# A change to a kernel

A Trainium2 kernel in raw Bass. Each change is traced through the code before it is run; then its result is given, and at the end why.

## The inputs

From the reference program:

~~~python
kernel_name = 'mk_hybrid_d1_jaxref_r8_f259c6'
~~~

The reference program's inputs, by name, type and shape:

~~~text
L0_attn_a_x: float32 [16, 256, 128]
L0_attn_a_head_dim_mask: int32 [128]
L0_attn_a_w_q: float32 [128, 128]
L0_attn_a_w_k: float32 [128, 128]
L0_attn_a_w_v: float32 [128, 128]
L0_attn_a_w_o: float32 [128, 128]
L0_attn_b_attn_W: float32 [128, 384]
L0_attn_b_attn_b: float32 [384]
L0_attn_b_out_W: float32 [128, 128]
L0_attn_b_out_b: float32 [128]
L0_ffn_router_w: float32 [128, 8]
L0_ffn_w1: float32 [8, 128, 512]
L0_ffn_b1: float32 [8, 512]
L0_ffn_w2: float32 [8, 512, 128]
L0_ffn_b2: float32 [8, 128]
L0_ffn_sw1: float32 [128, 512]
L0_ffn_sb1: float32 [512]
L0_ffn_sw2: float32 [512, 128]
L0_ffn_sb2: float32 [128]
~~~

## The kernel

This version passes the check below. Parts that the changes do not touch are left out, as marked.

~~~python
import math
from contextlib import ExitStack
import concourse.bass as bass
from concourse import mybir
ALU = mybir.AluOpType
ACT = mybir.ActivationFunctionType
AX = mybir.AxisListType
F32 = mybir.dt.float32
BF16 = mybir.dt.bfloat16
F32R = mybir.dt.float32r
I32 = mybir.dt.int32
U32 = mybir.dt.uint32
P = 128
SEQS, SEQ, D = 16, 256, 128
T = SEQS * SEQ
NT = T // P
PAIRS = SEQS // 2
# ... lines 18 to 20 left out
CH = 2
# ... lines 22 to 34 left out
MASKED = -1e30
SHARED_SCALE = 0.1
# ... lines 37 to 42 stand in the diff
DISPATCHED = 7
def need(eng, sem, value):
    if value > 0:
        eng.wait_ge(sem, value)
# ... lines 47 to 54 left out
def valid(pair):
    return 0 <= pair < PAIRS
def shifted_group(i, h, g, by):
    q = GRP * h + g + by
    return i + q // (2 * GRP), q // GRP % 2, q % GRP
class Signals:
    pass
def build(nc, x_in, hd_mask, w_q, w_k, w_v, w_o, attn_W, attn_b, out_W, out_b, router_w,
          w1, b1, w2, b2, sw1, sb1, sw2, sb2, out):
    with ExitStack() as ctx:
        def sb(name, shape, dt=F32):
            return ctx.enter_context(nc.sbuf_tensor(name, shape, dt))
        def sem(name):
            return ctx.enter_context(nc.semaphore(name))
# ... lines 69 to 75 stand in the diff
        rev = sb("rev", [P, E])
        neg_half = sb("neg_half", [P, 4])
# ... lines 78 to 98 left out
        r1 = sb("r1", [P, 4]); S_ = sb("S_", [P, 4, E]); t1 = sb("t1", [P, 4, E]); r2 = sb("r2", [P, 4])
        r3 = sb("r3", [P, 4]); t2 = sb("t2", [P, 4, E]); t3 = sb("t3", [P, 4, E]); r4 = sb("r4", [P, 4])
# ... lines 101 to 104 left out
        row_add = sb("row_add", [P, SLOT_TILES])
        zs = sb("zs", [P, NT]); gx = sb("gx", [P, NT, E]); es = sb("es", [P, NT]); den = sb("den", [P, NT])
# ... lines 107 to 118 stand in the diff
            pT = shared_place.enter_context(nc.sbuf_tensor("pT", [P, 2, SEQ], F32))
            gT = shared_place.enter_context(nc.sbuf_tensor("gT", [P, SEQ], F32))
        qks = sb("qks", [P, 2, 2, 2, SEQ], F32R)
        oT = sb("oT", [P, GRP, SEQ])
        on = sb("on", [P, 2, HEADS, HD]); onT = sb("onT", [P, SEQ]); osum = sb("osum", [P, 2, HEADS])
# ... lines 124 to 126 left out
        hT = sb("hT", [P, 2, FT, CH * P])
        w1_s = [sb(f"w1_s{k}", [P, F]) for k in range(2)]
# ... lines 129 to 136 stand in the diff
        S = Signals()
        S.const_pool = sem("const_pool")
        S.const_dve = sem("const_dve")
        S.x_head = sem("x_head")
        S.x_second = sem("x_second")
        S.x_tail = sem("x_tail")
        S.w_in = sem("w_in")
        S.w_moe_in = sem("w_moe_in")
        S.bias_in = sem("bias_in")
        S.bias_tr = sem("bias_tr")
        S.bias_set = sem("bias_set")
        S.w_tr = sem("w_tr")
        S.w_trs = sem("w_trs")
        S.wfold_mm = sem("wfold_mm")
        S.wfold = sem("wfold")
# ... lines 152 to 159 stand in the diff
        S.ln_rstd = sem("ln_rstd")
        S.xn_ready = sem("xn_ready")
        S.xn_tr = sem("xn_tr")
        S.xnT_ready = sem("xnT_ready")
        S.gv_done = sem("gv_done")
        S.gT_ready = sem("gT_ready")
        S.v_ready = sem("v_ready")
        S.scores_done = sem("scores_done")
        S.max_ready = sem("max_ready")
        S.probs_ready = sem("probs_ready")
        S.probs_tr = sem("probs_tr")
        S.pT_ready = sem("pT_ready")
        S.y_done = sem("y_done")
        S.rsum_ready = sem("rsum_ready")
        S.attn_added = sem("attn_added")
        S.ln2_stats = sem("ln2_stats")
        S.ln2_mv = sem("ln2_mv")
        S.ln2_ve = sem("ln2_ve")
        S.ln2_rstd = sem("ln2_rstd")
        S.xn2_ready = sem("xn2_ready")
        S.xn2_tr = sem("xn2_tr")
        S.xn2T_ready = sem("xn2T_ready")
        S.logits_done = sem("logits_done")
        S.lead = sem("lead")
        S.exped = sem("exped")
        S.second = sem("second")
        S.counts_done = sem("counts_done")
        S.placed = sem("placed")
        S.limits = sem("limits")
        S.gated = sem("gated")
        S.slots1 = sem("slots1")
        S.slots2_even = sem("slots2_even")
        S.slots2_odd = sem("slots2_odd")
        S.xg_tr = sem("xg_tr")
        S.row_set = sem("row_set")
        S.xT_hi = sem("xT_hi")
        S.xT_ready = sem("xT_ready")
        S.w1_hi = sem("w1_hi")
        S.sw1_split = sem("sw1_split")
        S.w1_split = sem("w1_split")
        S.bias_added = sem("bias_added")
        S.h_done = sem("h_done")
        S.h_ready = sem("h_ready")
        S.yo_done = sem("yo_done")
        S.yo_ready = sem("yo_ready")
        S.w1_in0 = sem("w1_in0")
        S.w1_in1 = sem("w1_in1")
        S.y_in0 = sem("y_in0")
        S.y_in1 = sem("y_in1")
        S.comb = sem("comb")
        S.y_used = sem("y_used")
        S.tail_scaled = sem("tail_scaled")
        S.tail_half_dve = sem("tail_half_dve")
        S.tail_dve = sem("tail_dve")
        S.stored = sem("stored")
        S.wb_in = sem("wb_in")
        S.init_b = sem("init_b")
        S.tb_done = sem("tb_done")
        S.tb_ready = sem("tb_ready")
        S.qk_done = sem("qk_done")
        S.qk32_ready = sem("qk32_ready")
        S.vb_done = sem("vb_done")
# ... lines 222 to 233 stand in the diff
        S.neg_set = sem("neg_set")
        S.c_done = sem("c_done")
        S.exp_done = sem("exp_done")
        S.aff_done = sem("aff_done")
        S.pv_done = sem("pv_done")
        S.ot_ready = sem("ot_ready")
        S.otr_done = sem("otr_done")
        S.osum_ready = sem("osum_ready")
        S.on_ready = sem("on_ready")
        S.onT_done = sem("onT_done")
        S.onT_ready = sem("onT_ready")
        S.pr_done = sem("pr_done")
        S.xb_added = sem("xb_added")
        S.ob_added = sem("ob_added")
        S.v_set = sem("v_set")
# ... lines 249 to 258 stand in the diff
        def quad_pieces(l, q):
            return max(item_of_piece(l, 2 * q), item_of_piece(l, 2 * q + 1)) + 1
        def yb(w, l):
            if w < 4:
                return bank[(4, 6)[w % 2]]
            return bank[7 - w % 2]
        def counted(bk):
            return bk[:, 256:384].rearrange("p (t k e) -> p t k e", t=4, k=2)
        @block.sync
        def _(sp):
# ... lines 269 to 278 left out
            sp.dma_start(b2_b[:, :, :], b2.unsqueeze(0).broadcast_to([P, E, D])).then_inc(S.w_moe_in, 16)
            sp.dma_start(sb2_b[:, :], sb2.unsqueeze(0).broadcast_to([P, D])).then_inc(S.w_moe_in, 16)
            sp.dma_start(qkv_w[:, :, :, :].rearrange("p h c d -> p (h c d)"), attn_W).then_inc(S.wb_in, 16)
            sp.dma_start(ow[:, :], out_W).then_inc(S.wb_in, 16)
            sp.dma_start(ob_b[:, :], out_b.unsqueeze(0).broadcast_to([P, D])).then_inc(S.wb_in, 16)
# ... lines 284 to 294 left out
            def load(l, c):
# ... lines 296 to 298 left out
                rows = x_slots[CH * P * c:CH * P * (c + 1), :].rearrange("(p j) d -> p (j d)", j=CH)
                sp.dma_start(xg[:, g % RING, :, :].rearrange("p j d -> p (j d)"), rows).then_inc(gat[g % RING], 16)
# ... lines 301 to 315 left out
            def y_load(p, c):
# ... lines 317 to 358 stand in the diff
            weights(E + 1)
            rows_back(0)
            for p in range(2):
                for c in range(2):
                    y_load(p, c)
# ... lines 364 to 367 left out
            for q in range(PAIRS):
                for c in range(2):
                    rows = y_rows[c * T + 512 * q:c * T + 512 * (q + 1), :].rearrange("(t p) d -> p t d", p=P)
                    sp.dma_start(y_all[:, c, 4 * q:4 * q + 4, :], rows).then_inc(y_back[q], 16)
# ... lines 372 to 376 left out
        def _(pool):
            n_const = 0
            def const(ins):
                nonlocal n_const
                n_const += 1
                return ins.then_inc(S.const_pool, 1)
# ... lines 383 to 387 left out
            pool.wait_ge(S.const_pool, 5)
            const(pool.affine_select(out=ident[:, :], in_=ident[:, :], compare_op=ALU.not_equal, fill=1.0,
                                     base=0, pattern=[[-1, P]], channel_multiplier=1))
            const(pool.affine_select(out=before[:, :], in_=before[:, :], compare_op=ALU.is_gt, fill=0.0,
                                     base=0, pattern=[[1, P]], channel_multiplier=-1))
            const(pool.memset(ones_bf[:, :], 1.0))
            const(pool.iota(rev[:, :], [[-1, E]], base=E, channel_multiplier=0, allow_small_or_imprecise_dtypes=True))
            const(pool.memset(base_row[0:2, 0:E], 1.0))
            pool.wait_ge(S.const_pool, 10)
            const(pool.iota(base_row[0:1, 0:E], [[-CAP, E]], base=-CAP, channel_multiplier=0, allow_small_or_imprecise_dtypes=True))
            const(pool.iota(base_row[0:1, E:2 * E], [[CAP, E]], base=0, channel_multiplier=0, allow_small_or_imprecise_dtypes=True))
            const(pool.iota(first_slot[:, :], [[CAP, E]], base=0, channel_multiplier=0, allow_small_or_imprecise_dtypes=True))
            const(pool.iota(end_slot[:, :], [[CAP, E]], base=CAP, channel_multiplier=0, allow_small_or_imprecise_dtypes=True))
# ... lines 401 to 407 stand in the diff
            def rstd_of(q, n):
# ... lines 409 to 433 left out
            def scatter(l, c):
                g = NCH * l + c
                pool.wait_ge(S.yo_ready, item_of_chunk(l, c) + 1)
# ... lines 437 to 443 stand in the diff
                    pool.indirect_dma_start(y_rows, bass.IndirectOffsetOnAxis(ap=row_cur[:, g % ROWS, j:j + 1], axis=0),
# ... lines 445 to 463 left out
            def attn_b_consts():
                pool.wait_ge(S.wb_in, 16 * 4)
# ... lines 466 to 484 stand in the diff
                pool.tensor_tensor(xs, xs, ob_b[:, :].unsqueeze(1).broadcast_to([P, 4, D]), ALU.add).then_inc(S.ob_added, 1)
            def attn_b_pair(i):
                for h in range(2):
                    for g in range(GRP):
                        if h == 1 and g == 2 and valid(i + 2):
                            rstd_of(i + 2, PAIRS + i + 3)
                        t, par, gg = shifted_group(i, h, g, -2)
# ... lines 492 to 520 left out
        def _(pe):
# ... lines 522 to 524 left out
            pe.wait_ge(S.const_pool, N_CONST_POOL)
# ... lines 526 to 532 left out
            pe.matmul(bank[2][:, P:2 * P], wT[:, 2, :], wo_m[:, :], start=True, stop=True).then_inc(S.wfold_mm, 1)
# ... lines 534 to 590 left out
            def counts(n, bk):
                q = n % PAIRS
                pe.wait_ge(S.second, SECOND * (n + 1))
# ... lines 594 to 636 left out
            for i in range(-2, PAIRS):
                attn_a_pair(i)
                if i == -1:
                    pe.wait_ge(S.bias_in, 16 * 5)
                    pe.transpose(R_[:, 0:38], bias_rows[:, :], ident[0:38, 0:38]).then_inc(S.bias_tr, 1)
# ... lines 642 to 656 left out
            def first_mm(l, w):
# ... lines 658 to 669 left out
                if w < 2 and l == 0:
                    if w == 0:
                        pe.wait_ge(S.gT_ready, SEQS)
                        pe.wait_ge(S.v_ready, SEQS)
                    else:
# ... lines 675 to 681 stand in the diff
                        m = pe.matmul(bk[:, (f % 2) * 256:(f % 2) * 256 + 256], wt[:, wp, f * P:(f + 1) * P],
                                      xT_hl[:, w % 2, xp, :], start=(p == 0), stop=(p == 2))
                m.then_inc(S.h_done, 1)
            def second_mm(l, w):
# ... lines 686 to 693 left out
                if w == 0:
                    pe.wait_ge((S.probs_ready, S.ot_ready)[l], (SEQS, 2 * SEQS)[l])
                elif w == 1:
                    pe.wait_ge((S.attn_added, S.xb_added)[l], SEQS)
# ... lines 698 to 704 left out
            def moe(l, start, upto):
                last = PAIRS * (l + 1) - 1
                for w in range(start, upto):
# ... lines 708 to 715 left out
                    if w == start:
                        if l == 0:
                            pe.wait_ge(S.pT_ready, SEQS)
                            counts(last - 1, bank[5])
                        else:
                            pe.wait_ge(S.on_ready, SEQS)
                        r_transpose(last)
                    elif w == start + 2:
# ... lines 724 to 776 stand in the diff
                    need(pe, S.ot_ready, 2 * n + g // 2)
# ... lines 778 to 787 stand in the diff
            def b_transpose(t, par):
# ... lines 789 to 792 left out
                for j in range(2):
                    m = pe.transpose(ZB[:, j * P:(j + 1) * P], xn[:, 2 * par + j, :], ident[:, :])
# ... lines 795 to 822 left out
            def out_project(t, par):
                n = 2 * t + par
                pe.wait_ge(S.onT_ready, n + 1)
                need(pe, S.qk32_ready, min(n + 5, SEQS))
                for qt in range(2):
                    m = pe.matmul(XB[:, qt * P:(qt + 1) * P], onT[:, qt * P:(qt + 1) * P], ow[:, :], start=True, stop=True)
                m.then_inc(S.pr_done, 1)
# ... lines 830 to 853 stand in the diff
                            if valid(i + 1):
# ... lines 855 to 857 left out
                        if g == 2:
                            if valid(i - 1):
                                out_project(i - 1, h)
# ... lines 861 to 863 left out
                                r_transpose(PAIRS + i - 2)
# ... lines 865 to 871 stand in the diff
                            pe.wait_ge(S.vb_ready, 1)
# ... lines 873 to 876 left out
                        t, par, gg = shifted_group(i, h, g, -GRP)
                        if g == 3 and valid(t):
# ... lines 879 to 882 left out
                                    pe.wait_ge(S.lead, LEAD * (PAIRS + i - 2) + 2)
# ... lines 884 to 903 stand in the diff
                pe.wait_ge(S.lead, LEAD * (n - 1) + 2)
# ... lines 905 to 908 left out
                out_project(t, 1)
                counts(n - 1, MB)
# ... lines 911 to 921 left out
        def _(act):
            for dst, src in ((wq, w_q), (wk, w_k), (wv, w_v), (wo, w_o)):
                act.dma_start(dst[:, :], src).then_inc(S.w_in, 16)
# ... lines 925 to 932 left out
            act.activation(wT[:, :, :].rearrange("p a d -> p (a d)"), bank[1][:, 0:3 * P], ACT.Copy).then_inc(S.w_trs, 1)
            RT_, GV_, SC_, PT_, R_ = bank[0], bank[1], bank[3:5], bank[5], bank[7]
            def xnT_copy(n):
# ... lines 936 to 938 left out
                act.activation(xnT[:, n % 2, :], RT_[:, 0:SEQ], ACT.Copy).then_inc(S.xnT_ready, 1)
            def v_copy(n):
                need(act, S.y_done, n - 1)
                act.activation(v_s[:, n % 2, :, :].rearrange("p a d -> p (a d)"), GV_[:, SEQ:2 * SEQ], ACT.Copy).then_inc(S.v_ready, 1)
# ... lines 943 to 950 left out
            def g_copy(n):
                act.wait_ge(S.gv_done, n + 1)
                need(act, S.scores_done, n)
                act.activation(gT[:, :], GV_[:, 0:SEQ], ACT.Copy).then_inc(S.gT_ready, 1)
            def p_copy(n):
                act.wait_ge(S.probs_tr, n + 1)
                need(act, S.y_done, n)
                act.activation(pT[:, :, :].rearrange("p a k -> p (a k)"), PT_[:, :], ACT.Copy).then_inc(S.pT_ready, 1)
            def r_copy(n):
                act.wait_ge(S.xn2_tr, n + 1)
                t = 4 * (n % PAIRS)
                act.activation(xnT_all[:, t * P:(t + 4) * P], R_[:, :], ACT.Copy).then_inc(S.xn2T_ready, 1)
            def gate_exps(n):
                q = n % PAIRS
                act.wait_ge(S.lead, LEAD * n + 2)
                act.activation(G[:, 4 * q:4 * q + 4, :], S_[:, :, :], ACT.Exp).then_inc(S.exped, 1)
# ... lines 967 to 992 left out
            for i in range(-2, PAIRS):
                attn_a_pair(i)
                if i == -1:
                    act.wait_ge(S.bias_tr, 1)
                    act.activation(bias_T[:, :], R_[:, 0:38], ACT.Copy).then_inc(S.bias_set, 1)
# ... lines 998 to 1019 left out
            def scale_tail(q):
                act.wait_ge(y_back[q], 32)
                act.wait_ge(S.gated, GATES * LAYERS)
# ... lines 1023 to 1029 stand in the diff
                need(act, S.otr_done, n)
                act.activation(oT[:, 2 * half:2 * half + 2, :].rearrange("p g t -> p (g t)"), OB[:, :], ACT.Copy).then_inc(S.ot_ready, 1)
            def on_copy(t, par):
# ... lines 1033 to 1035 left out
                act.activation(onT[:, :], XB[:, 0:SEQ], ACT.Copy).then_inc(S.onT_ready, 1)
            def bt_copy(t, par):
# ... lines 1038 to 1040 left out
                act.activation(xnT[:, par, :], ZB[:, 0:SEQ], ACT.Copy).then_inc(S.tb_ready, 1)
            def qk_bias(t, par):
# ... lines 1043 to 1045 left out
                act.activation(qk32[:, 0, :], XB[:, 0:SEQ], ACT.Identity, bias=bq_s[:, 0:1], scale=HD ** -0.5)
                act.activation(qk32[:, 1, :], XB[:, SEQ:2 * SEQ], ACT.Identity, bias=bias_T[:, 37:38]).then_inc(S.qk32_ready, 1)
# ... lines 1048 to 1060 stand in the diff
                need(act, S.pv_done, GRP * (n - 1))
                act.activation(v_ext[:, par, :, :, 0:HD], v_s[:, par, :, :].rearrange("p k (h d) -> p k h d", d=HD), ACT.Copy
                               ).then_inc(S.v_set, 1)
            def attn_b_pair(i):
                for h in range(2):
                    for g in range(GRP):
                        t, par, gg = shifted_group(i, h, g, -GRP)
# ... lines 1068 to 1075 left out
                            qk_bias(i + 1, h)
                        if i == -1 and h == 0 and g == 2:
# ... lines 1078 to 1086 stand in the diff
                        if g == 3 and h == 1 and valid(i - 2):
                            gate_exps(PAIRS + i - 2)
                        t, par, gg = shifted_group(i, h, g, GRP)
                        if g == 3 and valid(t):
# ... lines 1091 to 1097 stand in the diff
                exps_b(t, 1, 3)
                r_copy(n - 1)
# ... lines 1100 to 1112 left out
        def _(dve):
# ... lines 1114 to 1157 left out
            def lead(n, k):
                q, done = n % PAIRS, LEAD * n + k
                if k == 0:
                    dve.wait_ge(S.logits_done, n + 1)
                    dve.tensor_reduce(r1[:, :], logits, AX.X, ALU.max).then_inc(S.lead, 1)
# ... lines 1163 to 1170 left out
                elif k == 3:
                    dve.tensor_reduce(r2[:, :], t1[:, :, :], AX.X, ALU.max).then_inc(S.lead, 1)
                else:
                    dve.tensor_tensor(MK[:, 4 * q:4 * q + 4, E:2 * E], t1[:, :, :], over_e(r2[:, :]), ALU.is_equal).then_inc(S.lead, 1)
            def second(n, k):
                q, done = n % PAIRS, SECOND * n + k
                mk = MK[:, 4 * q:4 * q + 4, :]
                if k == 0:
                    dve.wait_ge(S.exped, n + 1)
                    dve.wait_ge(S.lead, LEAD * (n + 1))
                    dve.scalar_tensor_tensor(out=t2[:, :, :], in0=mk[:, :, E:2 * E], scalar=0.5, in1=G[:, 4 * q:4 * q + 4, :],
                                             op0=ALU.is_lt, op1=ALU.mult).then_inc(S.second, 1)
                    return
                dve.wait_ge(S.second, done)
                if k == 1:
                    dve.tensor_reduce(r3[:, :], t2[:, :, :], AX.X, ALU.max).then_inc(S.second, 1)
                elif k == 2:
                    dve.tensor_tensor(t3[:, :, :], t2[:, :, :], over_e(r3[:, :]), ALU.is_equal).then_inc(S.second, 1)
                elif k == 3:
                    dve.tensor_tensor(t3[:, :, :], t3[:, :, :], rev_b, ALU.mult).then_inc(S.second, 1)
                elif k == 4:
                    dve.tensor_reduce(r4[:, :], t3[:, :, :], AX.X, ALU.max).then_inc(S.second, 1)
                elif k == 5:
                    dve.tensor_tensor(mk[:, :, 0:E], t3[:, :, :], over_e(r4[:, :]), ALU.is_equal).then_inc(S.second, 1)
                elif k == 6:
                    dve.tensor_reduce(cnt[:, :], mk.rearrange("p t e -> p e t"), AX.X, ALU.add).then_inc(S.second, 1)
                else:
                    need(dve, S.counts_done, n)
                    new, old = acc[:, n % 2, :], acc[:, (n + 1) % 2, :]
                    if q == 0:
                        dve.tensor_copy(new, cnt[:, :]).then_inc(S.second, 1)
                    else:
                        dve.tensor_tensor(new, old, cnt[:, :], ALU.add).then_inc(S.second, 1)
            def placed(n, k, bk):
                q, done = n % PAIRS, PLACED * n + k
                rr = RR[:, 4 * q:4 * q + 4, :]
                if k == 0:
                    dve.wait_ge(S.counts_done, n + 1)
                    mk = MK[:, 4 * q:4 * q + 4, :].unsqueeze(2).broadcast_to([P, 4, 2, 2 * E])
                    dve.tensor_tensor(sel[:, :, :, :], mk, counted(bk), ALU.mult).then_inc(S.placed, 1)
                    return
                dve.wait_ge(S.placed, min(done, PLACED * n + 3))
                if k == 1:
                    dve.tensor_reduce(rr.rearrange("p t r -> p (t r)"), sel[:, :, :, :].rearrange("p t k (c e) -> p (t k c) e", c=2),
                                      AX.X, ALU.add).then_inc(S.placed, 1)
                elif k == 2:
                    dve.tensor_scalar(far[:, :, :], rr[:, :, 2:4], float(CAP), FAR, ALU.is_ge, ALU.mult).then_inc(S.placed, 1)
# ... lines 1218 to 1222 left out
            def limits(l, k):
# ... lines 1224 to 1236 left out
                elif k == 3:
                    dve.tensor_tensor(slots(ge1), slots(slot_id), over_s(lim1), ALU.is_ge).then_inc(S.limits, 1)
                elif k == 4:
                    dve.wait_ge(S.limits, done)
                    dve.tensor_tensor(slots(ge2), slots(slot_id), over_s(lim2), ALU.is_ge).then_inc(S.limits, 1)
# ... lines 1242 to 1287 left out
            def maxes(n):
                par = n % 2
                dve.wait_ge(S.scores_done, n + 1)
                dve.tensor_reduce(negmax[:, par, :], SC_[par][:, :].rearrange("p (q k) -> p q k", q=2), AX.X, ALU.max,
                                  negate=True).then_inc(S.max_ready, 1)
# ... lines 1293 to 1371 left out
            for i in range(-2, PAIRS):
                if i == -1:
# ... lines 1374 to 1381 left out
                    dve.tensor_copy(m_vo[:, :], bank[2][:, P:2 * P]).then_inc(S.wfold, 1)
# ... lines 1383 to 1405 left out
            def y_copy(l, w):
                n, p = ITEMS * l + w, piece_of(l, w)
                rows = yb(w, l)[:, 0:CH * P].rearrange("p (a d) -> p a d", a=CH)
# ... lines 1409 to 1484 left out
            def combine(q, c):
# ... lines 1486 to 1490 left out
                for j in range(4):
                    t = 4 * q + j
# ... lines 1493 to 1512 stand in the diff
                                  ALU.subtract).then_inc(S.hilo_done, 1)
            def v_bias(t, par):
# ... lines 1515 to 1517 left out
                dve.tensor_tensor(v_s[:, par, :, :], ZB[:, 0:SEQ].rearrange("p (k d) -> p k d", k=2),
                                  bv_b[:, :, :].rearrange("p h d -> p (h d)").unsqueeze(1).broadcast_to([P, 2, D]),
# ... lines 1520 to 1533 left out
            def add_out(t, par):
# ... lines 1535 to 1538 left out
                dve.tensor_tensor(xs, xs, XB[:, 0:SEQ].rearrange("p (k d) -> p k d", k=2), ALU.add).then_inc(S.xb_added, 1)
# ... lines 1540 to 1546 left out
            def attn_b_pair(i):
                for h in range(2):
# ... lines 1549 to 1556 stand in the diff
                            placed(PAIRS + i - 3, 1, MB)
# ... lines 1558 to 1561 left out
                        if g == 3 and valid(i - 1):
# ... lines 1563 to 1578 stand in the diff
                            placed(PAIRS + i - 3, 3, MB)
                            placed(PAIRS + i - 3, 4, MB)
                        if first:
# ... lines 1582 to 1610 left out
            def attn_b_end():
# ... lines 1612 to 1632 left out
                dve.wait_ge(S.xb_added, SEQS)
# ... lines 1634 to 1669 left out
~~~

## The check

Each version is built for the chip and then run in the instruction-level simulator with its race detector on. The run must end, and the outputs must be finite and agree with the reference within bounds. A version can fail by a data race, a semaphore race, a deadlock, NaN or inf, wrong values, a read of memory that it has not written, or a refusal by the build. The simulator fills memory that was never written with NaN and refuses most reads of bytes that still belong to an earlier tile.

## Change 1, to the kernel above

~~~diff
--- before.py
+++ after.py
@@ -37,6 +37,9 @@
 HEADS, HD = 16, 8
 GRP = HEADS // 4
 LAYERS = 2
+PARTS = 3
+QK_LOADS = 2 * PARTS * GRP
+UNITS = GRP * SEQS
 LEAD, SECOND, PLACED = 5, 8, 5
 LIMITS, GATES = 7, 14
 START = 3
@@ -69,7 +72,8 @@
         x_slots = nc.dram_tensor("x_slots", [E * CAP, XR], F32).ap()
         y_rows = nc.dram_tensor("y_rows", [2 * T, D], F32).ap()
         qk_rows = nc.dram_tensor("qk_rows", [2, P, 2, 2, SEQ], F32).ap()
-        bank = [ctx.enter_context(nc.psum_tensor(f"bank{k}", [P, 512], F32)) for k in range(8)]
+        front_banks = ctx.enter_context(nc.psum_tensor("front_banks", [P, 4, 512], F32))
+        bank = [front_banks[:, k, :] for k in range(4)] + [ctx.enter_context(nc.psum_tensor(f"bank{k}", [P, 512], F32)) for k in range(4, 8)]
         ident = sb("ident", [P, P])
         before = sb("before", [P, P], BF16)
         ones_bf = sb("ones_bf", [P, P], BF16)
@@ -107,12 +111,12 @@
         gk = sb("gk", [P, 2, NT]); gate = sb("gate", [P, 2, NT])
         with ExitStack() as shared_place:
             y_all = shared_place.enter_context(nc.sbuf_tensor("y_all", [P, 2, NT, D], F32))
-        bdk = sb("bdk", [P, 2, GRP, 4, SEQ], F32R)
+        kh = sb("kh", [P, 3, GRP, SEQ], F32R); qh = sb("qh", [P, 3, GRP, SEQ], F32R)
+        v_ext = sb("v_ext", [P, 2, 2, HEADS, 32])
         with ExitStack() as shared_place:
             xg = shared_place.enter_context(nc.sbuf_tensor("xg", [P, RING, CH, XR], F32))
             yo = shared_place.enter_context(nc.sbuf_tensor("yo", [P, RING, CH, D], F32))
-        pt = sb("pt", [P, 2, 3, 512])
-        qc = sb("qc", [P, 2, GRP, SEQ], F32R)
+        pt = sb("pt", [P, 2, 2, 3, 2, P])
         qk32 = sb("qk32", [P, 2, SEQ])
         with ExitStack() as shared_place:
             probs = shared_place.enter_context(nc.sbuf_tensor("probs", [P, 2, 2, SEQ], F32))
@@ -129,8 +133,7 @@
         w2_s = [sb(f"w2_s{k}", [P, FT, D]) for k in range(2)]
         row_cur = sb("row_cur", [P, ROWS, CH], U32)
         yab = sb("yab", [P, 2, 4, D])
-        v_ext = sb("v_ext", [P, 2, 2, HEADS, 32])
-        negp = sb("negp", [P, 2, 2, P])
+        negp = sb("negp", [P, 2, P]); negs = sb("negs", [P, 2, P], F32R)
         cmask = sb("cmask", [P, P], F32R); ident_r = sb("ident_r", [P, P], F32R)
         qkv_w = sb("qkv_w", [P, HEADS, 3, HD]); w3 = sb("w3", [P, 3, HEADS, HD]); ow = sb("ow", [P, D])
         bv_b = sb("bv_b", [P, HEADS, HD]); ob_b = sb("ob_b", [P, D]); bq_s = sb("bq_s", [P, 1])
@@ -152,8 +155,6 @@
         S.zero_set = sem("zero_set")
         S.slots_zeroed = sem("slots_zeroed")
         S.rows_zeroed = sem("rows_zeroed")
-        S.bdk_zeroed = sem("bdk_zeroed")
-        S.bdk_ones = sem("bdk_ones")
         S.ln_stats = sem("ln_stats")
         S.ln_mv = sem("ln_mv")
         S.ln_ve = sem("ln_ve")
@@ -222,12 +223,6 @@
         S.vb_ready = sem("vb_ready")
         S.hilo_hi = sem("hilo_hi")
         S.hilo_done = sem("hilo_done")
-        S.qks_stored0 = sem("qks_stored0")
-        S.qks_stored1 = sem("qks_stored1")
-        S.bdk_in0 = sem("bdk_in0")
-        S.bdk_in1 = sem("bdk_in1")
-        S.qc_in0 = sem("qc_in0")
-        S.qc_in1 = sem("qc_in1")
         S.a_done = sem("a_done")
         S.amax_done = sem("amax_done")
         S.negT_done = sem("negT_done")
@@ -249,10 +244,13 @@
         gat = [sem(f"loaded{k}") for k in range(RING)]
         sca = [sem(f"scattered{k}") for k in range(RING)]
         y_back = [sem(f"y_back{k}") for k in range(PAIRS)]
+        qks_stored = [sem(f"qks_stored{k}") for k in range(2)]
+        qk_in = [sem(f"qk_in{k}") for k in range(3)]
+        neg_in = [sem(f"neg_in{k}") for k in range(4)]
         slots2 = (S.slots2_even, S.slots2_odd)
         x_rows = x_in.rearrange("b (h p) d -> p (b h) d", p=P)
         out_rows = out.rearrange("b (h p) d -> p (b h) d", p=P)
-        N_CONST_POOL = 19
+        N_CONST_POOL = 18
         block = ctx.enter_context(nc.Block())
         TAIL_SCALE = {52: (0, 1), 53: (2, 3), 54: (4, 5), 55: (6, 7)}
         TAIL_STEP = {53: (0, 1), 54: (2, 3), 55: (4, 5)}
@@ -317,42 +315,40 @@
                 need(sp, (S.comb, S.y_used)[c], p)
                 rows = y_rows[c * T + 512 * p:c * T + 512 * (p + 1), :].rearrange("(t q) d -> q t d", q=P)
                 sp.dma_start(yab[:, c, :, :], rows).then_inc(y_in[c], 16)
-            def restack(t, par):
+            def split_heads(t, par):
                 n = 2 * t + par
-                rows_stored, k_in, q_in = ((S.qks_stored0, S.bdk_in0, S.qc_in0), (S.qks_stored1, S.bdk_in1, S.qc_in1))[par]
                 sp.wait_ge(S.hilo_done, n + 1)
-                need(sp, k_in, 16 * 12 * t)
-                need(sp, q_in, 48 * t)
-                sp.dma_start(qk_rows[par], qks[:, par, :, :, :].bitcast(F32)).then_inc(rows_stored, 16)
-                sp.wait_ge(rows_stored, 16 * t + 16)
-                need(sp, S.c_done, 3 * GRP * (n - 1))
+                need(sp, qk_in[(n - 2) % 3], 16 * QK_LOADS * ((n - 2) // 3 + 1))
+                sp.dma_start(qk_rows[par], qks[:, par, :, :, :].bitcast(F32)).then_inc(qks_stored[par], 16)
+                sp.wait_ge(qks_stored[par], 16 * t + 16)
+                need(sp, S.c_done, 2 * GRP * (n - 2))
                 rows = qk_rows[par].rearrange("(g r) a b t -> r g a b t", g=GRP)
-                for part, half in enumerate((0, 1, 0)):
-                    for j in range(4):
-                        r = HD * j
-                        sp.dma_start(bdk[32 * part + r:32 * part + r + HD, par, :, j, :].bitcast(F32), rows[r:r + HD, :, half, 1, :]
-                                     ).then_inc(k_in, 16)
-                for part, half in enumerate((0, 0, 1)):
-                    sp.dma_start(qc[32 * part:32 * part + 32, par, :, :].bitcast(F32), rows[:, :, half, 0, :]).then_inc(q_in, 16)
+                for dst, which, halves in ((kh, 1, (0, 1, 0)), (qh, 0, (0, 0, 1))):
+                    for part, half in enumerate(halves):
+                        for j in range(4):
+                            r = 32 * j + HD * part
+                            sp.dma_start(dst[r:r + HD, n % 3, :, :].bitcast(F32), rows[HD * j:HD * j + HD, :, half, which, :]
+                                         ).then_inc(qk_in[n % 3], 16)
+            def neg_rows(t, par, g):
+                n, U = 2 * t + par, 2 * GRP * t + GRP * par + g
+                sp.wait_ge(S.neg_set, U + 1)
+                need(sp, S.c_done, 2 * (U - 3))
+                for c in range(2):
+                    sp.dma_start(qh[8 * PARTS:P:32, n % 3, g, c * P:c * P + P].bitcast(F32), negs[c:P:32, g % 2, :].bitcast(F32)).then_inc(neg_in[U % 4], 16)
             def attn_b_pair(i):
                 for h in range(2):
-                    if valid(i + 3):
-                        y_load(i + 3, h)
-                    if valid(i + 1):
-                        restack(i + 1, h)
+                    for g in range(GRP):
+                        if valid(i):
+                            neg_rows(i, h, g)
+                        if g == 1 and valid(i + 3):
+                            y_load(i + 3, h)
+                        if g == 2 and valid(i + 1):
+                            split_heads(i + 1, h)
             weights(0)
             weights(1)
             sp.dma_start(y_rows.rearrange("(p a r) d -> p a (r d)", p=P, a=8), zeros[:, 0:8 * D].unsqueeze(1).broadcast_to([P, 8, 8 * D])
                          ).then_inc(S.rows_zeroed, 16)
             sp.wait_ge(S.rows_zeroed, 16)
-            sp.dma_start(bdk[:, :, :, :, :].bitcast(F32).rearrange("p a g j t -> p (a g j t)"), y_rows.rearrange("(p r) d -> p (r d)", p=P)
-                         ).then_inc(S.bdk_zeroed, 16)
-            sp.wait_ge(S.bdk_zeroed, 16)
-            sp.wait_ge(S.const_pool, N_CONST_POOL)
-            for par in range(2):
-                for j in range(4):
-                    r = 96 + HD * j
-                    sp.dma_start(bdk[r:r + 1, par, :, j, :].bitcast(F32), oT[0:1, :, :]).then_inc(S.bdk_ones, 16)
             sp.wait_ge(S.slots_zeroed, 16)
             chunk_loads(0)
             weights(E)
@@ -401,7 +397,6 @@
             const(pool.iota(slot_id[:, :], [[CH * P, NCH], [1, CH]], base=0, channel_multiplier=CH, allow_small_or_imprecise_dtypes=True))
             const(pool.iota(xr[:, :, D:D + 1], [[P, NT], [0, 1]], base=0, channel_multiplier=1, allow_small_or_imprecise_dtypes=True))
             const(pool.memset(xr[:, :, D + 1:XR], 0.0))
-            const(pool.memset(oT[0:1, :, :], 1.0))
             const(pool.affine_select(out=cmask[:, :], in_=cmask[:, :], compare_op=ALU.is_ge, fill=MASKED,
                                      base=0, pattern=[[-1, P]], channel_multiplier=1))
             assert n_const == N_CONST_POOL, n_const
@@ -437,7 +432,7 @@
                 pool.wait_ge(S.row_set, g + 1)
                 if c == 0:
                     if l == 0:
-                        pool.wait_ge(S.bdk_zeroed, 16)
+                        pool.wait_ge(S.rows_zeroed, 16)
                     else:
                         pool.wait_ge(S.y_used, PAIRS)
                 for j in range(CH):
@@ -466,19 +461,18 @@
                 for c in range(3):
                     pool.tensor_copy(w3[:, c, :, :], qkv_w[:, :, c, :])
                 pool.tensor_copy(ident_r[:, :], ident[:, :])
-                pool.memset(negp[:, :, :, :], 0.0)
+                pool.memset(kh[:, :, :, :].bitcast(F32), 1.0)
+                pool.memset(negp[:, :, :], 0.0)
                 pool.memset(v_ext[:, :, :, :, 0:HD], 0.0)
                 pool.memset(v_ext[:, :, :, :, HD + 1:32], 0.0)
                 pool.memset(v_ext[:, :, :, :, HD:HD + 1], 1.0).then_inc(S.init_b, 1)
             def causal(t, par, g):
                 U = 2 * GRP * t + GRP * par + g
-                pool.wait_ge(S.exp_done, 3 * U + 3)
-                first = pt[:, g % 2, 0:2, :].rearrange("p u (j q) -> p (u j) q", j=2)[:, :, 0:P]
-                second = pt[:, g % 2, 2, :].rearrange("p (j q) -> p j q", j=4)
-                for blk in (first, second):
-                    a = pool.affine_select(out=blk, in_=blk, compare_op=ALU.is_ge, fill=0.0, base=0,
-                                           pattern=[[0, 4], [1, P]], channel_multiplier=-1)
-                a.then_inc(S.aff_done, 1)
+                for k in range(2):
+                    pool.wait_ge(S.exp_done, 2 * U + k + 1)
+                    blk = pt[:, g % 2, 1 - k, 0:2, :, :].rearrange("p c j q -> p (c j) q")
+                    pool.affine_select(out=blk, in_=blk, compare_op=ALU.is_ge, fill=0.0, base=0,
+                                       pattern=[[0, 4], [1, P]], channel_multiplier=-1).then_inc(S.aff_done, 1)
             def add_ob(i):
                 pool.wait_ge(S.xn_ready, PAIRS + i + 1)
                 xs = x[:, 4 * i:4 * i + 4, :]
@@ -675,7 +669,7 @@
                         pe.wait_ge(S.placed, PLACED * (PAIRS - 3) + 1)
                         pe.wait_ge(S.probs_ready, SEQS - 1)
                 if w < 2 and l == 1:
-                    pe.wait_ge((S.amax_done, S.exp_done)[w], 3 * GRP * SEQS)
+                    pe.wait_ge(S.exp_done, 2 * UNITS - w)
                 for f in range(FT):
                     bk = HB[2 * (w % 2) + f // 2]
                     for p, (wp, xp) in enumerate(((1, 0), (0, 1), (0, 0))):
@@ -724,53 +718,52 @@
                         counts(last, bank[5])
                     if c == -1:
                         x_tr(l, 0)
-            AB, CB, OB, MB, XB, ZB = bank[0:2], bank[2:4], bank[4], bank[5], bank[6], bank[7]
-            def pass1(t, par, g, k):
-                U = 2 * GRP * t + GRP * par + g
-                if k == 0:
-                    if g == 0:
-                        pe.wait_ge((S.qc_in0, S.qc_in1)[par], 48 * t + 48)
-                        pe.wait_ge((S.bdk_in0, S.bdk_in1)[par], 16 * 12 * (t + 1))
-                        if U == 0:
-                            pe.wait_ge(S.bdk_ones, 16 * 8)
-                bk, qt = AB[(g + k) % 2], min(k, 1)
-                need(pe, S.amax_done, 3 * U + k - 1)
-                q = qc[0:96, par, g, qt * P:qt * P + P]
-                if k == 0:
-                    pe.matmul(bk[:, :], q, bdk[0:96, par, g, :, 0:P], start=True, stop=False)
-                    m = pe.matmul(bk[:, :], ident_r[:, :], cmask[:, :].unsqueeze(1).broadcast_to([P, 4, P]),
-                                  start=False, stop=True)
-                else:
-                    pe.matmul(bk[:, :], q, bdk[0:96, par, g, 2 * k - 2:2 * k, :], start=True, stop=False)
-                    m = pe.matmul(bk[:, :].rearrange("p (j k) -> p j k", j=2)[:, :, P:SEQ], ident_r[:, :],
-                                  cmask[:, :].unsqueeze(1).broadcast_to([P, 2, P]), start=False, stop=True)
-                m.then_inc(S.a_done, 1)
+            OB, MB, XB, ZB = bank[4:8]
+            def scores(t1, p1, g1, t2, p2, g2, k):
+                U1, U2 = 2 * GRP * t1 + GRP * p1 + g1, 2 * GRP * t2 + GRP * p2 + g2
+                n1, n2 = 2 * t1 + p1, 2 * t2 + p2
+                first, second = (2 * k, 2 * k + 1), (2 - 2 * k, 3 - 2 * k)
+                if valid(t1):
+                    if g1 == 0 and k == 0:
+                        pe.wait_ge(qk_in[n1 % 3], 16 * QK_LOADS * (n1 // 3 + 1))
+                    need(pe, S.exp_done, 2 * (U1 - 3) + k)
+                if valid(t2):
+                    if k == 0:
+                        pe.wait_ge(neg_in[U2 % 4], 32 * (U2 // 4 + 1))
+                    pe.wait_ge(S.amax_done, min(2 * (U2 + 3) + k, 2 * UNITS))
+                for wide in (True, False):
+                    if valid(t1):
+                        for j in first:
+                            q = qh[32 * j:32 * j + 8 * PARTS, n1 % 3, g1, :]
+                            keys = kh[32 * j:32 * j + 8 * PARTS, n1 % 3, g1, :]
+                            if wide:
+                                pe.matmul(bank[j][:, P:3 * P], q[:, P:SEQ], keys, start=True, stop=False)
+                            else:
+                                pe.matmul(bank[j][:, 0:P], q[:, 0:P], keys[:, 0:P], start=False, stop=False)
+                    if valid(t2):
+                        for j in second:
+                            q = qh[32 * j:32 * j + 8 * PARTS + 1, n2 % 3, g2, :]
+                            keys = kh[32 * j:32 * j + 8 * PARTS + 1, n2 % 3, g2, :]
+                            if wide:
+                                m = pe.matmul(bank[j][:, P:3 * P], keys[:, 0:P], q, start=True, stop=True)
+                            else:
+                                m = pe.matmul(bank[j][:, 0:P], keys[:, P:SEQ], q[:, P:SEQ], start=True, stop=True)
+                if valid(t2):
+                    m.then_inc(S.c_done, 1)
+                if valid(t1):
+                    for j in first:
+                        m = pe.matmul(bank[j][:, 0:3 * P].rearrange("p (c k) -> p c k", c=3)[:, 0:3:2, :], ident_r[:, :],
+                                      cmask[:, :].unsqueeze(1).broadcast_to([P, 2, P]), start=False, stop=True)
+                    m.then_inc(S.a_done, 1)
             def neg_transpose(t, par, g):
                 U = 2 * GRP * t + GRP * par + g
-                pe.wait_ge(S.amax_done, 3 * U + 3)
+                pe.wait_ge(S.amax_done, 2 * U + 2)
                 need(pe, S.neg_set, U)
-                for qt in range(2):
-                    m = pe.transpose(MB[:, qt * P:qt * P + P], negp[:, g % 2, qt, :], ident[:, :])
-                m.then_inc(S.negT_done, 1)
-            def pass2(t, par, g, k):
-                U = 2 * GRP * t + GRP * par + g
-                if k == 0:
-                    pe.wait_ge(S.neg_set, U + 1)
-                bk = CB[(g + k) % 2]
-                need(pe, S.exp_done, 3 * U + k - 1)
-                if k < 2:
-                    for j in range(2):
-                        m = pe.matmul(bk[:, j * SEQ:j * SEQ + SEQ], bdk[:, par, g, 2 * k + j, 0:P], qc[:, par, g, :],
-                                      start=True, stop=True)
-                else:
-                    for j in range(4):
-                        m = pe.matmul(bk[:, j * P:j * P + P], bdk[:, par, g, j, P:SEQ], qc[:, par, g, P:SEQ],
-                                      start=True, stop=True)
-                m.then_inc(S.c_done, 1)
+                pe.transpose(MB[:, 0:P], negp[:, g % 2, :], ident[:, :]).then_inc(S.negT_done, 1)
             def values(t, par, g):
                 n = 2 * t + par
                 U = GRP * n + g
-                pe.wait_ge(S.aff_done, U + 1)
+                pe.wait_ge(S.aff_done, 2 * U + 2)
                 if g == 0:
                     pe.wait_ge(S.v_set, n + 1)
                 if g % 2 == 0:
@@ -778,10 +771,7 @@
                 c0 = (g % 2) * SEQ
                 for kt in range(2):
                     for j in range(4):
-                        if kt == 0:
-                            rhs = pt[:, g % 2, j // 2, (j % 2) * SEQ:(j % 2) * SEQ + SEQ]
-                        else:
-                            rhs = pt[:, g % 2, 2, j * P:j * P + P]
+                        rhs = pt[:, g % 2, j // 2, 0, j % 2, :] if kt else pt[:, g % 2, j // 2, 1:3, j % 2, :]
                         m = pe.matmul(OB[32 * j:32 * j + 32, c0 + kt * P:c0 + SEQ], v_ext[:, par, kt, 4 * g + j, :], rhs,
                                       start=(kt == 0), stop=(kt == 1))
                 m.then_inc(S.pv_done, 1)
@@ -830,24 +820,15 @@
             def attn_b_pair(i):
                 for h in range(2):
                     for g in range(GRP):
-                        g1, g2, g3 = (shifted_group(i, h, g, -k) for k in (1, 2, 3))
+                        ahead, behind, g3 = (shifted_group(i, h, g, k) for k in (1, -2, -3))
+                        scores(*ahead, *behind, 0)
                         if valid(i):
-                            pass1(i, h, g, 0)
-                        if valid(g1[0]):
                             if g == 3 and h == 0 and valid(i - 3):
                                 pe.wait_ge(S.placed, PLACED * (PAIRS + i - 3) + 1)
-                            neg_transpose(*g1)
-                        if valid(i):
-                            pass1(i, h, g, 1)
-                        if valid(g2[0]):
-                            pass2(*g2, 0)
-                            pass2(*g2, 1)
-                        if valid(i):
-                            pass1(i, h, g, 2)
+                            neg_transpose(i, h, g)
                         if valid(g3[0]):
                             values(*g3)
-                        if valid(g2[0]):
-                            pass2(*g2, 2)
+                        scores(*ahead, *behind, 1)
                         if g == 0:
                             if valid(i - 1):
                                 on_transpose(i - 1, h)
@@ -865,7 +846,7 @@
                             if valid(i - 2) and h == 1:
                                 r_logits(PAIRS + i - 2)
                             if valid(i - 3) and h == 0:
-                                pe.wait_ge(S.neg_set, min(2 * GRP * i + g, GRP * SEQS))
+                                pe.wait_ge(S.neg_set, min(2 * GRP * i + g + 1, UNITS))
                                 counts(PAIRS + i - 3, MB)
                         if i == -1 and h == 0 and g == 2:
                             first_mm(0, ITEMS - 1)
@@ -884,20 +865,17 @@
                             o_back(t, par)
             def attn_b_end():
                 t, n = PAIRS - 1, 2 * PAIRS - 1
-                neg_transpose(t, 1, 3)
-                pass2(t, 1, 2, 0)
-                pass2(t, 1, 2, 1)
+                scores(PAIRS, 0, 1, t, 1, 2, 0)
                 values(t, 1, 1)
-                pass2(t, 1, 2, 2)
+                scores(PAIRS, 0, 1, t, 1, 2, 1)
                 on_transpose(t, 0)
-                pass2(t, 1, 3, 0)
-                pass2(t, 1, 3, 1)
+                scores(PAIRS, 0, 2, t, 1, 3, 0)
                 values(t, 1, 2)
-                pass2(t, 1, 3, 2)
+                scores(PAIRS, 0, 2, t, 1, 3, 1)
                 r_transpose(n - 1)
                 counts(n - 2, MB)
+                out_project(t, 0)
                 first_mm(1, 0)
-                out_project(t, 0)
                 r_logits(n - 1)
                 values(t, 1, 3)
                 first_mm(1, 1)
@@ -1023,7 +1001,7 @@
                 for t in range(4 * q, 4 * q + 4):
                     a = act.activation(y_all[:, 1, t, :], y_all[:, 1, t, :], ACT.Copy, scale=gate[:, 1, t:t + 1])
                 a.then_inc(S.tail_scaled, 1)
-            AB, CB, OB, MB, XB, ZB = bank[0:2], bank[2:4], bank[4], bank[5], bank[6], bank[7]
+            OB, MB, XB, ZB = bank[4:8]
             def o_copy(t, par, half):
                 n = 2 * t + par
                 act.wait_ge(S.pv_done, GRP * n + 2 * half + 2)
@@ -1048,13 +1026,17 @@
             def neg_copy(t, par, g):
                 U = 2 * GRP * t + GRP * par + g
                 act.wait_ge(S.negT_done, U + 1)
-                act.activation(qc[96:P, par, g, :], MB[96:P, 0:SEQ], ACT.Copy).then_inc(S.neg_set, 1)
+                need(act, neg_in[(U - 2) % 4], 32 * ((U - 2) // 4 + 1))
+                act.activation(negs[:, g % 2, :], MB[:, 0:P], ACT.Copy).then_inc(S.neg_set, 1)
             def exps_b(t, par, g):
                 U = 2 * GRP * t + GRP * par + g
                 need(act, S.pv_done, U - 1)
-                for k in range(3):
-                    act.wait_ge(S.c_done, 3 * U + k + 1)
-                    act.activation(pt[:, g % 2, k, :], CB[(g + k) % 2][:, :], ACT.Exp).then_inc(S.exp_done, 1)
+                for k in range(2):
+                    first = 2 - 2 * k
+                    act.wait_ge(S.c_done, 2 * U + k + 1)
+                    act.activation(pt[:, g % 2, 1 - k, :, :, :].rearrange("p c j q -> p j c q"),
+                                   front_banks[:, first:first + 2, 0:3 * P].rearrange("p j (c q) -> p j c q", c=3), ACT.Exp
+                                   ).then_inc(S.exp_done, 1)
             def place_v(t, par):
                 n = 2 * t + par
                 act.wait_ge(S.vb_ready, n + 1)
@@ -1078,9 +1060,8 @@
                             silus(0, ITEMS - 1)
                         if g == 3 and h == 0 and valid(i - 2):
                             r_copy(PAIRS + i - 2)
-                        t, par, gg = shifted_group(i, h, g, -1)
-                        if valid(t):
-                            neg_copy(t, par, gg)
+                        if valid(i):
+                            neg_copy(i, h, g)
                         t, par, gg = shifted_group(i, h, g, -2)
                         if valid(t):
                             exps_b(t, par, gg)
@@ -1091,7 +1072,6 @@
                             place_v(t, par)
             def attn_b_end():
                 t, n = PAIRS - 1, 2 * PAIRS - 1
-                neg_copy(t, 1, 3)
                 exps_b(t, 1, 2)
                 on_copy(t, 0)
                 o_copy(t, 1, 0)
@@ -1493,20 +1473,20 @@
                     a = dve.scalar_tensor_tensor(out=x[:, t, :], in0=yab[:, c, j, :], scalar=gate[:, c, t:t + 1],
                                                  in1=x[:, t, :], op0=ALU.mult, op1=ALU.add)
                 a.then_inc((S.comb, S.y_used)[c], 1)
-            AB, CB, OB, MB, XB, ZB = bank[0:2], bank[2:4], bank[4], bank[5], bank[6], bank[7]
+            MB, XB, ZB = bank[5:8]
             def max_b(t, par, g, k):
                 U = 2 * GRP * t + GRP * par + g
                 if k == 0:
                     need(dve, S.negT_done, U - 1)
-                dve.wait_ge(S.a_done, 3 * U + k + 1)
-                heads, first = (4, 0) if k == 0 else (2, 2 * k - 2)
-                dst = negp[:, g % 2, min(k, 1), 96:P].rearrange("p (j r) -> p j r", r=8)[:, first:first + heads, 0]
-                dve.tensor_reduce(dst, AB[(g + k) % 2][:, :].rearrange("p (j k) -> p j k", j=heads), AX.X, ALU.max,
-                                  negate=True).then_inc(S.amax_done, 1)
+                dve.wait_ge(S.a_done, 2 * U + k + 1)
+                dst = negp[:, g % 2, :].rearrange("p (j r) -> p j r", r=32)[:, 2 * k:2 * k + 2, :]
+                both = front_banks[:, 2 * k:2 * k + 2, :]
+                dve.tensor_reduce(dst[:, :, 0], both[:, :, 0:P], AX.X, ALU.max, negate=True)
+                dve.tensor_reduce(dst[:, :, 1], both[:, :, P:3 * P], AX.X, ALU.max, negate=True).then_inc(S.amax_done, 1)
             def split(t, par):
                 n = 2 * t + par
                 dve.wait_ge(S.qk32_ready, n + 1)
-                need(dve, (S.qks_stored0, S.qks_stored1)[par], 16 * t)
+                need(dve, qks_stored[par], 16 * t)
                 dve.tensor_copy(qks[:, par, 0, :, :], qk32[:, :, :]).then_inc(S.hilo_hi, 1)
                 dve.wait_ge(S.hilo_hi, n + 1)
                 dve.tensor_tensor(qks[:, par, 1, :, :], qk32[:, :, :], qks[:, par, 0, :, :].bitcast(F32),
@@ -1549,8 +1529,9 @@
                     for g in range(GRP):
                         first = valid(i - 2) and h == 1 and g == 3
                         again = valid(i - 3) and h == 0
-                        if valid(i):
-                            max_b(i, h, g, 0)
+                        n1 = shifted_group(i, h, g, 1)
+                        if valid(n1[0]):
+                            max_b(*n1, 0)
                         if again and g < 2:
                             second(PAIRS + i - 3, 4 * g)
                         if again and g == 3:
@@ -1563,16 +1544,14 @@
                             add_out(i - 1, h)
                         if first:
                             lead(PAIRS + i - 2, 0)
-                        if valid(i):
-                            max_b(i, h, g, 1)
+                        if valid(n1[0]):
+                            max_b(*n1, 1)
                         if again and g < 2:
                             second(PAIRS + i - 3, 4 * g + 1)
                         if again and g == 3:
                             placed(PAIRS + i - 3, 2, MB)
                         if first:
                             lead(PAIRS + i - 2, 1)
-                        if valid(i):
-                            max_b(i, h, g, 2)
                         if again and g < 2:
                             second(PAIRS + i - 3, 4 * g + 2)
                         if again and g == 3:
~~~

### Trace

1. The diff in order.
 - Constants: `PARTS = 3`, `QK_LOADS = 24`, `UNITS = 64`.
 - PSUM: banks 0-3 become one tensor `front_banks`; `bank[0:4]` are views of it.
 - SBUF: `kh`, `qh` and `v_ext` replace `bdk` over `y_all`; `pt` is reshaped, `qc` goes; `negp` shrinks, `negs` is new.
 - Semaphores: `bdk_*` and `qc_*` go; `qks_stored`, `qk_in[3]` and `neg_in[4]` come; `N_CONST_POOL` is 18.
 - SP: `split_heads` and `neg_rows` replace `restack`; the zeroing of `bdk` goes.
 - Pool: one const memset goes, a `kh` memset comes, `causal` goes per half, and `scatter` waits on `rows_zeroed`.
 - PE: `scores` replaces `pass1` and `pass2`; `neg_transpose`, `values`, the loop and `attn_b_end` change.
 - ACT: `neg_copy` and `exps_b`. DVE: `max_b` and its calls.

2. Space over `y_all`: 2*32*128*4 = 32768 B. `kh` and `qh` take 12288 B each and `v_ext` 8192 B, 32768 B in all. `y_all` is loaded only at the tail, after the routed chunks of layer 1's MoE, which need every attention output; the last reads of `v_ext` precede it. The sizes of `xg` and `yo` depend on `RING` and `XR`, left out, so whether `qk32`'s new offset meets them cannot be settled.

3. Does `kh` row 32j+24 hold ones before use? Pool memsets all of `kh` to 1.0 before `init_b` rises. The loads write rows 32j+8*part to 32j+8*part+7, that is 32j to 32j+23. Row 32j+24 of `qh` comes from `neg_rows`: `qh[24:128:32]`, four partitions, from `negs[c:P:32]`, also four. Sources and destinations match. The wait on `init_b` lies in left-out lines; `split_heads` follows `hilo_done`, whose chain uses `w3`, written by Pool ahead of `init_b`.

4. `split_heads` counts: 2 destinations x 3 parts x 4 j = 24 DMAs of 16, 384 per n. For n=0 and n=1, (n-2)//3+1 = 0, so no wait. For n=2, `qk_in[0]` >= 384 guards `qk_rows[0]`. Slot n%3 was held by n-3, whose last unit ends at `c_done` = 8(n-2) = `2 * GRP * (n - 2)`. For n=15 the target is 104, exactly units 0 to 51. It closes.

5. `neg_rows`: `neg_in[U % 4]` gets 32 per unit, and PE waits 32*(U//4+1). Reuse follows `c_done` >= 2(U-3), all of unit U-4, so the old PE wait has passed. `negs[g % 2]` is rewritten by `neg_copy(U)` after `neg_in[(U-2)%4]` is full. That is sound.

6. `scores` arithmetic. The wide matmul has `start=True` and clears the bank's bits; the narrow one with `start=False` finds clear bits and overwrites, as the Trainium skill's PSUM page states. The mask adds on columns 0:P and 2P:3P, the two diagonal blocks. The second pass puts (keys 1, queries 1) at c=0 and (keys 0, all queries) at c=1,2. `exps_b` keeps that order, `causal` masks c=0:2, and `values` takes 1:3 for kt=0 and 0 for kt=1. The values agree.

7. Bank handover in the steady loop: ahead U1 = s+1, behind U2 = s-2. At k=0, U1 writes banks 0,1, last filled by unit U1-4's second half; the wait is `exp_done` >= 2(U1-3), which covers it. At k=1, U1 writes banks 2,3, filled in this slot by unit U1-3's first half; the wait is 2(U1-3)+1, which covers it. U2 at k=0 writes banks 2,3 after `amax_done` >= 2(U2+3), the reads of unit U2+2. At k=1 it writes banks 0,1 after 2(U2+3)+1. So protection of a second pass against ACT's read of the previous second pass comes only through an intervening first pass, whose `exp_done` wait sits under `if valid(t1)`.

8. What happens when no first pass remains? Slot (7,1,2), s=62: ahead is unit 63, behind unit 60. Slot (7,1,3), s=63: ahead is (8,0,0), invalid, behind unit 61. Unit 61 k=0 goes to banks 2,3, last filled by unit 63's first pass; `amax_done` 128 covers that. Its k=1 in banks 0,1 is covered likewise.

9. `attn_b_end`: `scores(PAIRS, 0, 1, t, 1, 2, 0)` is unit 62, k=0, banks 2,3. These hold unit 61's k=0 result, read by ACT in `exps_b(7,1,1)`, finished at `exp_done` 123. The waits issued are `neg_in[62 % 4]` and `amax_done` min(130,128) = 128. `amax_done` 128 was already met in slot (7,1,3). `neg_in` for 62 needs `neg_set` 63, from `neg_copy(7,1,2)`, which ACT issues one slot before `exps_b(7,1,1)`. Neither implies 123. Left-out waits in that PE slot might, so the next overwrite is checked too.

10. Unit 63, k=0: `scores(PAIRS, 0, 2, t, 1, 3, 0)` writes banks 2,3 again, holding unit 62's k=0 scores, read by ACT's `exps_b(t, 1, 2)` at `exp_done` 125. The PE lines between are `values(t, 1, 1)` (waits `aff_done` 124, unit 61), the k=1 half of unit 62, and `on_transpose(t, 0)`. Could `on_transpose` supply the order by its hidden lines? ACT's end queue is `exps_b(t, 1, 2)`, then `on_copy(t, 0)`. `on_copy` consumes what `on_transpose(t, 0)` makes, so an ACT event that `on_transpose` waits for would sit before `on_copy`, and likely before `exps_b(t, 1, 2)`. `neg_in` for 63 needs `neg_set` 64, from slot (7,1,3), before that exp too. `values(t, 1, 2)`, the wait that does cover unit 62, is issued after the overwrite.

11. The removed `pass2` carried `need(pe, S.exp_done, 3 * U + k - 1)` on every call, the tail included; that wait left with it. Unit 62 k=1 is safe through `aff_done` 124. Unit 63 k=1 writes banks 0,1 after `values(t, 1, 2)` waits `aff_done` 126. So the k=0 halves in the tail are the open places.

12. Remaining: `max_b` reads banks 2k and 2k+1 after `a_done`, and `negp` reuse waits `negT_done` >= U-1. `first_mm(1, w)` waits 128 and 127, matching banks 0,1 and 2,3. These hold.

13. Forecast: the steady state is guarded, but in the tail PE writes banks 2,3 for unit 63 with nothing ordering it after ACT's exp read of unit 62 there. That is a PE write against an ACT read on one PSUM bank, which the race detector should report whatever the timing; wrong values would be only its consequence.

Verdict before the run: it fails with a data race (chance of passing: 8 in 100).

### Result

The version failed with a data race.

~~~text
PsumBankConflict: PSUM bank conflict (core 0): DVE READ(front_banks) and the earlier PE WRITE(front_banks) both use PSUM bank 0, partitions 0-31, and nothing orders them: the earlier instruction is PE instruction #1619 and engine DVE is only synchronized with PE instructions through #1608.
Prior Instruction I-4855 :  PE Matmult out=[dt.float32@front_banks_set:[[2048, 128], [256, 2], [1, 128]]] in=[dt.float32r@cmask_set:[[128, 128], [0, 2], [1, 128]], dt.float32r@ident_r_set:[[128, 128], [1, 128]]] start_tensor_calc=False stop_tensor_calc=True tile_size=(128, 128) tile_position=(0, 0) 
Current Instruction I-12714 : DVE TensorReduce wait:S[a_done]>=1 out=[dt.float32@negp_set:[[256, 128], [32, 2]]] in=[dt.float32@front_banks_set:[[2048, 128], [512, 2], [1, 128]]] op=AluOpType.max axis=AxisListType.X negate=True 
~~~

## Trying a fix

The message: DVE's `a_done` >= 1 read of banks 0 and 1 (unit 0, `k=0`) is synchronized with PE only through #1608; PE's mask matmul #1619 is not ordered with it. From #1608, six matmuls finish unit 0's `k=1`, four score unit 1, and the next, #1619, is unit 1's first mask in bank 0. Its only handover wait, `exp_done` 2*(1-3), is skipped; `scores` waits for `amax_done` only under `valid(t2)`. Unit 2's `k=0` is equally open, as `neg_transpose` for unit 0 supplies only 2 of 3. The first branch needs `amax_done` 2*U1+k-1. The mirror slip is step 10's tail: units 62 and 63 at `k=0` need `exp_done` 123 and 125, in general 2*U2+k-1. Both waits belong in `scores`, before either overwrite.

~~~diff
--- before.py
+++ after.py
@@ -728,8 +728,10 @@
                         pe.wait_ge(qk_in[n1 % 3], 16 * QK_LOADS * (n1 // 3 + 1))
                     need(pe, S.exp_done, 2 * (U1 - 3) + k)
+                    need(pe, S.amax_done, 2 * U1 + k - 1)
                 if valid(t2):
                     if k == 0:
                         pe.wait_ge(neg_in[U2 % 4], 32 * (U2 // 4 + 1))
                     pe.wait_ge(S.amax_done, min(2 * (U2 + 3) + k, 2 * UNITS))
+                    need(pe, S.exp_done, 2 * U2 + k - 1)
                 for wide in (True, False):
                     if valid(t1):
~~~

Units 1 and 2 now wait for the maxima they overwrite, and the tail waits for the exponentials of units 61 and 62. In the steady loop the existing waits already reach these counts. The counted DVE and ACT work needs only PE work issued earlier, so no cycle appears in the printed lines. No space changes. The remaining risk is a second fault in the neg rows, the left-out lines or the accuracy, which the early stop kept from view. Chance of passing: 80 in 100.

The patched version passed the check.

The pass confirms that the `amax_done` wait closes the reported start-up race. The `exp_done` wait orders the tail's overwrites, but no run tested that line alone, and the patched version was not run on a chip. In the steady loop both waits ask for counts that existing waits already reach, and at `k=1` the tail is already covered by `values`. No part of the change is given up, and no printed line shows another place to mend.

## Why change 1 failed

A bank may be overwritten only once its last reader is done. The Trainium skill's PSUM page says that a TensorE write and a VectorE read of one bank and quadrant at the same time raise `PSUM_COLLISION`, and the read mostly gets wrong data. Before the change, `pass1` had `need(pe, S.amax_done, 3 * U + k - 1)` on every call. A chip could be harmed too (not run).

The trace in hindsight. The forecast of a data race was right, but by a wrong cause: steps 9, 10, 11 and 13 blame the tail, whereas the message names the first two units.

Step 7 is true only with a unit behind; the first trips were not run through the code.
Step 12 is true of what it lists, but it checks only that `max_b` reads after `a_done`, and not that the read is ordered before the next unit's write, which is the missing order.
Step 13, "The steady state is guarded, but in the tail", misses the start-up.
Step 8, "covered likewise", is false: banks 0 and 1 last held unit 60's second half, needing `exp_done` 122, which `values` for unit 60 supplies. So the words "comes only through an intervening first pass" in step 7 are false as well.

The tail fault is likely real, though no run showed it; step 10 rests partly on left-out lines. The patched version closes it with `need(pe, S.exp_done, 2 * U2 + k - 1)`.

To carry over. When two passes are merged to share PSUM banks, run the first slots as well as the last: a wait placed under `if valid(...)` guards nothing in a slot where that unit does not exist, before the first unit or after the last, and a `need` whose target is not yet positive guards nothing either.
